# A change to a kernel

A Trainium2 kernel in raw Bass. Each change is traced through the code before it is run; then its result is given, and at the end why.

## The inputs

The reference program's inputs, by name, type and shape:

~~~text
L0_attn_x: float32 [16, 512, 256]
L0_attn_time_mix_k: float32 [1, 1, 256]
L0_attn_time_mix_v: float32 [1, 1, 256]
L0_attn_time_mix_r: float32 [1, 1, 256]
L0_attn_time_decay: float32 [16, 16]
L0_attn_time_first: float32 [16, 16]
L0_attn_Wk: float32 [256, 256]
L0_attn_Wv: float32 [256, 256]
L0_attn_Wr: float32 [256, 256]
L0_attn_Wo: float32 [256, 256]
L0_attn_ln_g: float32 [256]
L0_attn_ln_b: float32 [256]
L0_ffn_gate_weight: float32 [8, 256]
L0_ffn_w_gate: float32 [8, 128, 256]
L0_ffn_w_up: float32 [8, 128, 256]
L0_ffn_w_down: float32 [8, 256, 128]
L0_ffn_ws_gate: float32 [256, 256]
L0_ffn_ws_up: float32 [256, 256]
L0_ffn_ws_down: float32 [256, 256]
~~~

## The kernel

This version passes the check below. Parts that the changes do not touch are left out, as marked.

~~~python
from contextlib import ExitStack
import concourse.bass as bass
from concourse import mybir
F32 = mybir.dt.float32
F16 = mybir.dt.float16
U32 = mybir.dt.uint32
I32 = mybir.dt.int32
ALU = mybir.AluOpType
ACT = mybir.ActivationFunctionType
AX = mybir.AxisListType
P = 128
EPS = 1e-5
TOPK = 2
ROUTE_SCALE = 2.5
W_SCALE = 256.0
W_UNSCALE = 1.0 / W_SCALE
NSEQ, T, C = 16, 512, 256
NE, NSH = 8, 2
NCH = NSH + NE
KC, NT = C // P, T // P
# ... lines 21 to 26 left out
MOST = max(max(sizes) for sizes in SIZES.values())
# ... lines 28 to 33 left out
MIX_K, MIX_V, MIX_R, DECAY, FIRST, LN_G, LN_B = range(7)
N_ROWS, N_XT, N_XQ, N_Y, N_HID, N_XC = 3, 2, 3, 2, 2, 2
# ... lines 36 to 38 left out
SPLITS = ((0, NSH), (NSH, NSH + 4), (NSH + 4, NCH))
def group_of(f, s):
    return next(g for g in GROUPS[f] if s in MEMBERS[f, g])
# ... lines 42 to 48 stand in the diff
        self.tasks, self.after, self.urgency, self.begun, self.not_before = {}, {}, {}, {}, {}
        self.slow, self.active, self.window, self.beside = True, 0.0, 0, 0.0
        self.engines = {e: [] for e in ("pe", "act", "dve", "pool", "sp")}
    def add(self, engine, name, key, us, urgency, after=(), lag=0.1, not_before=0.0):
        self.tasks[name, key] = engine, us, lag
        self.not_before[name, key] = not_before
        self.after[name, key] = [a for a in after if a is not None]
        self.urgency[name, key] = urgency
# ... lines 57 to 169 left out
def schedule():
    plan = Plan()
    add = plan.add
# ... lines 173 to 191 left out
    for i, at in ((1, 2.0), (2, 24.0), (3, 40.0)):
# ... lines 193 to 204 left out
    def back(name, s, *more):
        return (name, (s - 1, *more)) if s > 0 else None
# ... lines 207 to 210 left out
    def rows_of(f, s, n, at):
# ... lines 212 to 225 left out
        add("dve", "places", (f, s), 1.0, at + 24,
            [("rank", (f, s)), ("y_places", (f, group_of(f, s) - 1)) if s > 0 and first_of(f, s) else None])
        for j in range(NT):
# ... lines 229 to 235 stand in the diff
        add("dve", "hidden_lo", key, 0.72, at + 4, [("hidden_hi", key)])
        add("pe", "down", key, 1.45, at + 5, [("hidden_lo", key)])
    def experts(f, g, at, gap):
# ... lines 239 to 241 left out
        add("pe", "table_turn", (f, g), 0.2, at - 18, [("table", (f, g))])
        add("dve", "table_out", (f, g), 0.2, at - 17, [("table_turn", (f, g))])
        add("dve", "y_places", (f, g), 1.6, at, [("table", (f, g)), ("places", rows[-1])])
# ... lines 245 to 251 stand in the diff
            add("act", "evac", key, 1.1, at + gap * q + 8, [("down", key)])
            add("sp", "y_store", (f, g, q), 0.6, at + gap * q + 9, [("evac", key)], lag=3.6)
    def gathered(f, s, at):
# ... lines 255 to 260 left out
    for s in range(NSEQ):
        at = a_at[s]
# ... lines 263 to 269 left out
        at = t_at[s]
        gathered("A", s, at - 14)
        moments("2", s, at, [("combine", ("A", s, h)) for h in range(HALVES)])
        add("act", "norm", ("2", s), 2.1, at + 5, [("rstd", ("2", s)), ("bonus", (s - 1, KC - 1)) if s else None])
# ... lines 274 to 281 stand in the diff
                + ([("kv_proj", (s, m - 1))] if m else []))
            add("act", "k_copy", (s, m), 0.62, at + 20 + 2 * m,
                [("kv_proj", (s, m)), back("scan_turn", s), back("o_lo", s)])
# ... lines 285 to 291 stand in the diff
            + [("r_copy", (s, m)) for m in range(KC)])
        add("pe", "scan_turn", (s,), 1.07, at + 30, [("receive", (s,))])
# ... lines 294 to 300 stand in the diff
        moments("3", s, at, [("out_resid", (s,))])
        rows_of("B", s, "3", at)
        gathered("B", s, b_at[MEMBERS["B", group_of("B", s)][-1]] + G_LAG + 12 * (s - MEMBERS["B", group_of("B", s)][0]))
        add("sp", "store", (s,), 0.6, at + 200, [("combine", ("B", s, h)) for h in range(HALVES)])
# ... lines 305 to 311 left out
        name, key = k
# ... lines 313 to 323 left out
    def frees(k):
        name, key = k
# ... lines 326 to 328 left out
            if done_of[taker, kind, b] == count:
                out.append((taker, kind, b))
        if name == "silu":
# ... lines 332 to 338 stand in the diff
        elif name == "kv":
            gone(("kv_proj", key), "bank", 1)
        elif name == "r_copy":
            gone(("r_proj", key[:1]), "bank", key[1])
        elif name in ("stats_o", "out_resid", "evac", "resid"):
            taker = {"stats_o": ("scan_turn", key), "out_resid": ("out_proj", key), "evac": ("down", key),
# ... lines 345 to 347 left out
        elif name in ("top2", "places", "table", "table_out", "o_scale", "o_center"):
# ... lines 349 to 367 left out
        name, key = k
# ... lines 369 to 381 left out
def program(nc, x, w_chunks, w_attn, w_router, channels, consts_in, xs, ys, out):
# ... lines 383 to 386 left out
        for name, key in tasks:
            seen[name] = nth[name, key] = seen.get(name, 0) + 1
    def val(name, *key, per=1, part=None):
        return (nth[name, key] - 1) * per + (per if part is None else part + 1)
# ... lines 391 to 398 left out
    with ExitStack() as ctx:
        def sb(name, shape, dt=F32):
            return ctx.enter_context(nc.sbuf_tensor(name, shape, dt))
        def sem(name):
            return ctx.enter_context(nc.semaphore(name))
# ... lines 404 to 414 stand in the diff
        decay = sb("decay", [P, KC])
        acc = sb("acc", [P, NSEQ, NT, C])
        w_stage = acc[:, NSEQ // 2:, :, :].rearrange("p s j c -> p (s j c)")[:, 0:NCH * CW]\
            .rearrange("p (c u n) -> p c u n", c=NCH, u=6)
        y_got = sb("y_got", [P, NT, TOPK, C])
        a_stage = y_got.rearrange("p j k c -> p (j k) c").rearrange("p (a k) c -> p a k c", a=4)
        r_sb = sb("r_sb", [P, KC, T])
# ... lines 422 to 427 left out
        xc_h = sb("xc_h", [P, N_XC, KC, T], F16)
        xc_l = sb("xc_l", [P, N_XC, KC, T], F16)
# ... lines 430 to 442 left out
        earlier = sb("earlier", [P, P], F16)
# ... lines 444 to 476 left out
        back = sb("back", [P, MOST * NT * TOPK])
# ... lines 478 to 505 left out
        w_hi_done, w_split = sem("w_hi_done"), sem("w_split")
# ... lines 507 to 524 left out
        total_done, table_step, table_done = sem("total_done"), sem("table_step"), sem("table_done")
        table_turned, table_out = sem("table_turned"), sem("table_out")
        first_added, combined = sem("first_added"), sem("combined")
# ... lines 528 to 533 stand in the diff
        received, scan_turned = sem("received"), sem("scan_turned")
        o_hi_done, o_lo_done, out_proj_done = sem("o_hi_done"), sem("o_lo_done"), sem("out_proj_done")
        out_resid_done = sem("out_resid_done")
        def released(name, key, b):
            if name == "gate_up":
                return (silu_done, gated_done)[b], chunk_no[key] + 1
            if name == "down":
                if key[0] == "E":
# ... lines 542 to 548 stand in the diff
                return r_copied, val("r_copy", *key, b)
            if name == "scan_turn":
                return stats_done["o"], val("stats_o", *key)
            if name == "out_proj":
                return out_resid_done, val("out_resid", *key, per=NT, part=2 * b + 1)
# ... lines 554 to 564 left out
        def bank_of(name, key, b):
            return has[(name, key), "out" if name == "down" else "bank"][b] + (N_BANKS if name == "down" else 0)
        block = ctx.enter_context(nc.Block())
        @block.sync
        def _(sp):
# ... lines 570 to 572 left out
            def load(s):
                if s >= NSEQ // 2:
                    sp.wait_ge(w_split, 4)
                if s >= 4:
                    sp.wait_ge(x_in[s % 4], 16 * (s // 4))
                sp.dma_start(acc[:, s], x_tok[s]).then_inc(x_in[s % 4], 16)
            def turn_rows(f, s):
                n = row_no[f, s]
                sp.wait_ge(row_hi_done, val("row_hi", f, s))
                sp.wait_ge(row_lo_done, val("row_lo", f, s))
                if n >= N_XT:
                    old = row_sets[n - N_XT]
                    sp.wait_ge(up_done, chunk_no["S", *old, NSH - 1] + 1)
                    sp.wait_ge(router_done, val("router", *old))
# ... lines 587 to 589 left out
            def tails(f, g):
                sp.wait_ge(table_done, val("table", f, g))
# ... lines 592 to 595 left out
                for e in range(NE):
                    sp.dma_start(to[bass.ds(at[e], P), :], zeros[:]).then_inc(tails_in, 16)
                sp.dma_start(to[NE * REGION:NE * REGION + P, :], zeros[:]).then_inc(tails_in, 16)
            def fetch(f, g, q):
                n = quad_no[f, g, q]
                if q == 0:
                    sp.wait_ge(table_out, val("table_out", f, g))
                    n_rows = row_no[f, MEMBERS[f, g][-1]] + 1
                    for b in range(N_ROWS):
                        sp.wait_ge(scattered[b], 16 * NT * TOPK * uses(n_rows, b, N_ROWS))
                    sp.wait_ge(tails_in, 16 * (NE + 1) * val("tails", f, g))
# ... lines 607 to 609 left out
                if n >= N_XQ:
                    sp.wait_ge(up_done, chunk_no["E", *quads[n - N_XQ]] + 1)
# ... lines 612 to 615 left out
            def y_store(f, g, q):
                n = quad_no[f, g, q]
                sp.wait_ge(evac_done, val("evac", "E", f, g, q, per=2))
                sp.dma_start(ys[f, g][4 * q * P:4 * (q + 1) * P, :].rearrange("(j p) c -> p j c", p=P),
                             y_sb[:, n % N_Y]).then_inc(y_stored[n % N_Y], 16)
            def store(s):
                sp.wait_ge(combined, max(val("combine", "B", s, h) for h in range(HALVES)))
# ... lines 623 to 639 left out
        def _(pool):
# ... lines 641 to 673 left out
            def scatter(f, s, j):
                n = row_no[f, s]
                pool.wait_ge(pos_done, val("places", f, s))
                pool.wait_ge(row_hi_done, val("row_hi", f, s))
# ... lines 678 to 684 left out
            def gather(f, s, h):
                n, g_no = got_by[h].index((f, s, h)), group_of(f, s)
                pool.wait_ge(y_placed, val("y_places", f, g_no))
# ... lines 688 to 692 left out
                else:
                    pool.wait_ge(w_split, 6)
# ... lines 695 to 711 left out
        def _(pe):
            expert_cols = {}
            def bank_free(name, key, b):
                old = had[(name, key), "out" if name == "down" else "bank"][b]
                if old:
                    (old_name, old_key), old_b = old
                    pe.wait_ge(*released(old_name, old_key, old_b))
                return bank_of(name, key, b)
            def gate_up(what, f, *which):
                key = (what, f, *which)
                if what == "S":
                    s, c = which
                    n = row_no[f, s]
                    if (f, s) == ("A", 0):
                        pe.wait_ge(w_split, 2)
                    pe.wait_ge(xt_in[n % N_XT], 64 * (n // N_XT + 1))
                    cols = slice(c * P, (c + 1) * P)
                    for b, done in ((0, gate_done), (1, up_done)):
                        bank = bank_free("gate_up", key, b)
                        for k in range(KC):
                            hi, lo = xt[:, n % N_XT, k, :], xt[:, n % N_XT, KC + k, :]
                            nc.tensor.matmul(ps[:, bank, :], w_hi[2 * k + b][:, cols], hi, start=(k == 0), stop=False)
                            nc.tensor.matmul(ps[:, bank, :], w_hi[2 * k + b][:, cols], lo, start=False, stop=False)
                            mm = nc.tensor.matmul(ps[:, bank, :], w_lo[2 * k + b][:, cols], hi, start=False,
                                                  stop=(k == KC - 1))
                        mm.then_inc(done, 1)
                    return
                g, q = which
                n = quad_no[f, g, q]
                if q == 0:
                    pe.wait_ge(w_split, 4)
                    pe.wait_ge(table_out, val("table_out", f, g))
# ... lines 744 to 754 stand in the diff
                    for j in range(4):
                        half = ps[:, bank, j * P:(j + 1) * P]
                        cols = bass.ds(first[j], P)
                        for k in range(KC):
                            hi = xq[:, n % N_XQ, k, j * P:(j + 1) * P]
                            lo = xq[:, n % N_XQ, KC + k, j * P:(j + 1) * P]
                            nc.tensor.matmul(half, w_hi[2 * k + b][:, cols], hi, start=(j == 0 and k == 0),
                                             stop=False, skip_group_check=True)
                            nc.tensor.matmul(half, w_hi[2 * k + b][:, cols], lo, start=False, stop=False,
                                             skip_group_check=True)
                            mm = nc.tensor.matmul(half, w_lo[2 * k + b][:, cols], hi, start=False,
                                                  stop=(j == 3 and k == KC - 1), skip_group_check=True)
                    mm.then_inc(done, 1)
            def down(what, f, *which):
# ... lines 769 to 772 left out
                first = what == "E" or which[1] == 0
# ... lines 774 to 779 left out
                for j in range(NT):
                    tok = slice(j * P, (j + 1) * P)
                    half = ps[:, out[j // 2], (j % 2) * C:(j % 2 + 1) * C].rearrange("p (h n) -> p h n", h=2)
                    cols = slice(which[1] * P, (which[1] + 1) * P) if what == "S" else bass.ds(expert_cols[key][j], P)
                    nc.tensor.matmul(half, hid_h[:, b, tok], w_hi[DOWN][:, :, cols], start=(first and j % 2 == 0),
                                     stop=False, skip_group_check=True)
                    nc.tensor.matmul(half, hid_l[:, b, tok], w_hi[DOWN][:, :, cols], start=False, stop=False,
                                     skip_group_check=True)
                    mm = nc.tensor.matmul(half, hid_h[:, b, tok], w_lo[DOWN][:, :, cols], start=False,
                                          stop=(last and j % 2 == 1), skip_group_check=True)
                mm.then_inc(down_done, 1)
            def router(f, s):
                n = row_no[f, s]
                pe.wait_ge(xt_in[n % N_XT], 64 * (n // N_XT + 1))
                if n == 0:
                    pe.wait_ge(w_split, 1)
                bank = bank_free("router", (f, s), 0)
                for j in range(NT):
                    tok = slice(j * P, (j + 1) * P)
                    cell = ps[:, bank, j * 2 * NE:(j + 1) * 2 * NE]
                    for k in range(KC):
# ... lines 801 to 803 left out
                        mm = nc.tensor.matmul(cell[:, 0:NE], xt[:, n % N_XT, KC + k, tok], r_both[:, k, 0, :],
                                              start=False, stop=(j == NT - 1 and k == KC - 1),
                                              skip_group_check=True)
                mm.then_inc(router_done, 1)
            def rank(f, s):
# ... lines 809 to 811 left out
                mm = nc.tensor.matmul(here, earlier[:], either[:], start=True, stop=False, skip_group_check=True)
                for j in range(NT - 1):
                    mm = nc.tensor.matmul(here[:, j + 1:, :], ones[:],
                                          either[:, j:j + 1, :].to_broadcast([P, NT - 1 - j, NE]),
                                          start=False, stop=False, skip_group_check=True)
                if not first_of(f, s):
                    pe.wait_ge(carry_done, val("choose", f, s - 1))
                    mm = nc.tensor.matmul(here, ones[:],
                                          carry[f][:, s % 2, :].unsqueeze(1).to_broadcast([P, NT, NE]),
                                          start=False, stop=True, skip_group_check=True)
                mm.then_inc(rank_done, 1)
# ... lines 823 to 833 left out
            def turn2(s):
                pe.wait_ge(norm_done["2"], s + 1)
                for m in range(KC):
                    bank = bank_free("turn2", (s,), m)
                    for j in range(NT):
                        mm = nc.tensor.transpose(ps[:, bank, j * P:(j + 1) * P],
                                                 norm2[:, j, m * P:(m + 1) * P], ident[:])
# ... lines 841 to 862 stand in the diff
                    pe.wait_ge(w_split, 5)
                pe.wait_ge(turn_hi_done, val("turn_hi", s, KC - 1))
                pe.wait_ge(turn_lo_done, val("turn_lo", s, KC - 1))
                for b, done in ((0, k_done), (1, v_done)):
# ... lines 867 to 875 stand in the diff
                    bank = bank_free("scan_turn", (s,), b)
                    for j in range(2):
                        for m in range(KC):
                            t0 = (2 * b + j) * P
                            mm = nc.tensor.transpose(ps[:, bank, j * C + m * P:j * C + (m + 1) * P],
                                                     state[:, m, t0:t0 + P], ident[:])
                mm.then_inc(scan_turned, 1)
            def out_proj(s):
                bank = [bank_free("out_proj", (s,), b) for b in range(2)]
                if s == 0:
                    pe.wait_ge(w_split, 6)
                pe.wait_ge(o_hi_done, s + 1)
                pe.wait_ge(o_lo_done, s + 1)
                for b in range(2):
                    for j in range(2):
                        tok = slice((2 * b + j) * P, (2 * b + j + 1) * P)
                        half = ps[:, bank[b], j * C:(j + 1) * C]
                        for k in range(KC):
                            nc.tensor.matmul(half, oh[:, k, tok], ao_hi[:, k, :], start=(k == 0 and j == 0),
                                             stop=False, skip_group_check=True)
                            nc.tensor.matmul(half, oh[:, k, tok], ao_lo[:, k, :], start=False, stop=False,
                                             skip_group_check=True)
                            mm = nc.tensor.matmul(half, ol[:, k, tok], ao_hi[:, k, :], start=False,
                                                  stop=(k == KC - 1 and j == 1), skip_group_check=True)
                    mm.then_inc(out_proj_done, 1)
            def o_bias_mm():
# ... lines 902 to 904 left out
                for k in range(KC):
                    mm = nc.tensor.matmul(ps[:, bank, 0:C], b_wide[:, k, :], a_stage[:, 3, k, :],
                                          start=(k == 0), stop=(k == KC - 1))
                mm.then_inc(bias_done, 1)
            def o_mean():
                bank = bank_free("o_mean", (), 0)
                pe.wait_ge(scaled_done, 1)
                for k in range(KC):
                    mm = nc.tensor.matmul(ps[:, bank, 0:C], ones32, a_stage[:, 3, k, :],
                                          start=(k == 0), stop=(k == KC - 1))
                mm.then_inc(mean_done, 1)
# ... lines 916 to 923 left out
        def _(act):
            act.dma_start(chan[:], channels).then_inc(chan_in, 16)
# ... lines 926 to 930 left out
            def split_hi(i, _):
                if i == 0:
                    act.wait_ge(router_in, 16)
                    nc.scalar.activation(r_both[:, :, 0, :], r_stage[:], ACT.Copy, scale=W_SCALE)\
                        .then_inc(w_hi_done, 1)
                elif i <= len(SPLITS):
                    first, last = SPLITS[i - 1]
                    act.wait_ge(w_in[i - 1], 16 * (last - first))
                    for p in range(DOWN):
                        nc.scalar.activation(w_hi[p][:, first * P:last * P].rearrange("p (c n) -> p c n", n=P),
                                             w_stage[:, first:last, p], ACT.Copy, scale=W_SCALE)
                    for half in range(2):
                        ins = nc.scalar.activation(
                            w_hi[DOWN][:, half, first * P:last * P].rearrange("p (c n) -> p c n", n=P),
                            w_stage[:, first:last, DOWN + half], ACT.Copy, scale=W_SCALE)
# ... lines 946 to 958 stand in the diff
            def silu(*key):
                i = chunk_no[key]
# ... lines 961 to 963 left out
                nc.scalar.activation(hid[:, i % N_HID, :], ps[:, bank_of("gate_up", key, 0), :], ACT.Silu,
                                     scale=W_UNSCALE).then_inc(silu_done, 1)
            def hidden_hi(*key):
# ... lines 967 to 970 left out
                nc.scalar.copy(hid_h[:, i % N_HID, :], hid[:, i % N_HID, :]).then_inc(hi_done, 1)
            def evac(*key):
# ... lines 973 to 976 left out
                for b in range(2):
                    nc.scalar.copy(y_sb[:, n % N_Y, 2 * b:2 * b + 2, :].rearrange("p j c -> p (j c)"),
                                   ps[:, bank_of("down", key, b), :]).then_inc(evac_done, 1)
            def norm(n, s):
                act.wait_ge(rstd_done[n], s + 1)
                to = norm2 if n == "2" else norm32
# ... lines 983 to 986 left out
                for j in range(NT):
                    ins = nc.scalar.activation(to[:, j, :], acc[:, s, j, :], ACT.Identity,
                                               bias=shift_t[n][:, j:j + 1], scale=rstd_t[n][:, j:j + 1])
                ins.then_inc(norm_done[n], 1)
            def row_hi(f, s):
# ... lines 992 to 994 left out
                    act.wait_ge(scattered[n % N_ROWS], 16 * NT * TOPK * (n // N_ROWS))
                nc.scalar.copy(rows[:, n % N_ROWS, :, 0:C], norm32[:]).then_inc(row_hi_done, 1)
# ... lines 997 to 1005 stand in the diff
                    act.wait_ge(scan_turned, s)
                    act.wait_ge(o_lo_done, s)
                nc.scalar.activation(k_sb[:, m, :], ps[:, bank_of("kv_proj", (s, m), 0), :], ACT.Copy,
# ... lines 1009 to 1016 stand in the diff
                act.wait_ge(received, s + 1)
                if s > 0:
                    act.wait_ge(out_proj_done, 2 * s)
                nc.scalar.copy(oh[:], state[:]).then_inc(o_hi_done, 1)
            def o_bias_out():
                act.wait_ge(bias_done, 1)
                nc.scalar.copy(o_bias[:], ps[:, bank_of("o_bias", (), 0), 0:C]).then_inc(bias_out, 1)
            act.wait_ge(const_set, 7)
# ... lines 1025 to 1032 stand in the diff
        def _(dve):
            v = nc.vector
            def split_lo(i, _):
                dve.wait_ge(w_hi_done, i + 1)
                def low(lo, full, hi):
                    return v.scalar_tensor_tensor(out=lo, in0=full, scalar=W_SCALE, in1=hi, op0=ALU.mult,
                                                  op1=ALU.subtract)
                if i == 0:
                    low(r_both[:, :, 1, :], r_stage[:], r_both[:, :, 0, :]).then_inc(w_split, 1)
                elif i <= len(SPLITS):
                    first, last = SPLITS[i - 1]
                    cols = slice(first * P, last * P)
                    for p in range(DOWN):
                        low(w_lo[p][:, cols].rearrange("p (c n) -> p c n", n=P), w_stage[:, first:last, p],
                            w_hi[p][:, cols].rearrange("p (c n) -> p c n", n=P))
                    for half in range(2):
                        ins = low(w_lo[DOWN][:, half, cols].rearrange("p (c n) -> p c n", n=P),
                                  w_stage[:, first:last, DOWN + half],
# ... lines 1051 to 1064 stand in the diff
                i = chunk_no[key]
                dve.wait_ge(up_done, i + 1)
                dve.wait_ge(silu_done, i + 1)
                v.scalar_tensor_tensor(out=hid[:, i % N_HID, :], in0=ps[:, bank_of("gate_up", key, 1), :],
                                       scalar=W_UNSCALE, in1=hid[:, i % N_HID, :], op0=ALU.mult,
                                       op1=ALU.mult).then_inc(gated_done, 1)
# ... lines 1071 to 1083 left out
            def combine(f, s, h):
# ... lines 1085 to 1088 left out
                for k in range(TOPK):
                    if k == 1:
                        dve.wait_ge(first_added, val("combine", f, s, h))
                    for j in range(2 * h, 2 * h + 2):
                        ins = v.scalar_tensor_tensor(out=acc[:, s, j, :], in0=y_got[:, j, k, :],
                                                     scalar=share[:, s, j, k:k + 1], in1=acc[:, s, j, :],
                                                     op0=ALU.mult, op1=ALU.add)
                    ins.then_inc((first_added, combined)[k], 1)
            def stats(n, s):
# ... lines 1098 to 1101 left out
                else:
                    dve.wait_ge(out_resid_done, val("out_resid", s, per=NT))
# ... lines 1104 to 1107 left out
                ins.then_inc(stats_done[n], 1)
# ... lines 1109 to 1113 left out
                ins.then_inc(moments_done[n], 1)
# ... lines 1115 to 1118 left out
            def stats_o(s):
# ... lines 1120 to 1125 left out
                ins.then_inc(stats_done["o"], 1)
# ... lines 1127 to 1131 left out
                ins.then_inc(moments_done["o"], 1)
                dve.wait_ge(moments_done["o"], s + 1)
                v.tensor_scalar(var_eps["o"][:], mean_var["o"][:, :, 1], EPS, W_SCALE * W_SCALE,
                                ALU.add, ALU.mult).then_inc(var_done["o"], 1)
            def row_lo(f, s):
                n = row_no[f, s]
                dve.wait_ge(row_hi_done, val("row_hi", f, s))
# ... lines 1139 to 1185 left out
            def weights(f, s):
# ... lines 1187 to 1197 left out
                v.scalar_tensor_tensor(out=share[:, s], in0=score[:], scalar=0.5 * ROUTE_SCALE * W_UNSCALE,
                                       in1=score_inv[:].unsqueeze(2).to_broadcast([P, NT, TOPK]),
                                       op0=ALU.mult, op1=ALU.mult).then_inc(weights_done, 1)
# ... lines 1201 to 1244 left out
            def y_places(f, g):
# ... lines 1246 to 1257 left out
                v.tensor_tensor(wide, wide, jump[:, 0:NE - 1].unsqueeze(1).to_broadcast(all_),
                                ALU.mult).then_inc(behind_step, 1)
# ... lines 1260 to 1262 left out
                v.tensor_tensor(y_pos[:, seqs[0]:seqs[-1] + 1].rearrange("p s j k -> p (s j k)"),
                                flat, summed, ALU.subtract).then_inc(y_placed, 1)
            def table_out_(f, g):
                dve.wait_ge(table_turned, val("table_turn", f, g))
                v.tensor_copy(tab[f, g][:], ps[0:2, bank_of("table_turn", (f, g), 0), 0:BLOCKS[f, g]])\
# ... lines 1268 to 1277 stand in the diff
                dve.wait_ge(turned2, 2 * s + 2)
                v.scalar_tensor_tensor(out=kv_sb[:, m, :], in0=ps[:, bank_of("kv_proj", (s, m), 1), :],
                                       scalar=W_UNSCALE, in1=k_sb[:, m, :], op0=ALU.mult, op1=ALU.mult)\
                    .then_inc(kv_done, 1)
            def scan(s, m):
                dve.wait_ge(kv_done, 2 * s + m + 1)
                v.tensor_tensor_scan(state[:, m, :], decay[:, m:m + 1].to_broadcast([P, T]), kv_sb[:, m, :],
                                     0.0, ALU.mult, ALU.add).then_inc(scan_done, 1)
            def bonus(s, m):
                dve.wait_ge(scan_done, 2 * s + m + 1)
                v.scalar_tensor_tensor(out=state[:, m, :], in0=kv_sb[:, m, :], scalar=chan[:, FIRST, m:m + 1],
                                       in1=state[:, m, :], op0=ALU.mult, op1=ALU.add).then_inc(bonus_done, 1)
            def receive(s):
                dve.wait_ge(bonus_done, 2 * s + 2)
                dve.wait_ge(r_copied, 2 * s + 2)
                v.tensor_tensor(state[:], state[:], r_sb[:], ALU.mult).then_inc(received, 1)
            def o_lo(s):
# ... lines 1295 to 1297 left out
                v.tensor_tensor(ol[:], state[:], oh[:], ALU.subtract).then_inc(o_lo_done, 1)
            def out_resid(s):
# ... lines 1300 to 1308 left out
            def o_scale():
                dve.wait_ge(bias_done, 1)
                for k in range(KC):
                    ins = v.tensor_scalar(a_stage[:, 3, k, :], a_stage[:, 3, k, :], chan[:, LN_G, k:k + 1],
                                          None, ALU.mult)
                ins.then_inc(scaled_done, 1)
            def o_center():
                dve.wait_ge(mean_done, 1)
                for k in range(KC):
                    ins = v.tensor_tensor(a_stage[:, 3, k, :], a_stage[:, 3, k, :],
                                          ps[:, bank_of("o_mean", (), 0), 0:C], ALU.subtract)
                ins.then_inc(centered, 1)
# ... lines 1321 to 1329 stand in the diff
            last_wide.then_inc(wide_done, 1)
# ... lines 1331 to 1337 stand in the diff
                do[name](*key)
def kernel(**inputs):
    import numpy as np
# ... lines 1341 to 1375 left out
    xs = {(f, g): nc.dram_tensor(f"xs{f}{g}", [X_ROWS, 2 * C], F16).ap() for f, g in BLOCKS}
# ... lines 1377 to 1380 left out
~~~

## The check

Each version is built for the chip and then run in the instruction-level simulator with its race detector on. The run must end, and the outputs must be finite and agree with the reference within bounds. A version can fail by a data race, a semaphore race, a deadlock, NaN or inf, wrong values, a read of memory that it has not written, or a refusal by the build. The simulator fills memory that was never written with NaN and refuses most reads of bytes that still belong to an earlier tile. The race detector takes semaphore waits and drains, with what follows from them, as order. Queue order serves between TensorE's matmuls and transposes, except in the row-tile case below; on another engine it does not order a compute instruction's write after an earlier compute instruction's read, whatever the distance. It also counts as data races, when nothing orders them, two engines on one PSUM bank and 32-partition quadrant, reads included; two matmuls from different row tiles of one tiling mode into one bank and quadrant; and two Pool instructions in which different Q7 cores both read or both write the same 16 partitions, the cores being counted from each operand's start partition. A wait on an engine's compute instruction covers its earlier compute instructions. Most reads of SBUF or PSUM bytes last written under another tensor's name are refused, padding included.

## Change 1, to the kernel above

~~~diff
--- before.py
+++ after.py
@@ -42,7 +42,7 @@
 def first_of(f, s):
     return MEMBERS[f, group_of(f, s)][0] == s
 class Plan:
-    WINDOW, FULL, BESIDE = 3.413, 0.75, 0.7
+    WINDOW, FULL, BESIDE = 3.413, 0.75, 0.9
     RINGS = ("xt", "xq", "rows", "hid", "y")
     BEHIND = {"top2": "weights", "choose": "places", "route_exp": "weights"}
     def __init__(self):
@@ -229,7 +229,7 @@
             add("pool", "scatter", (f, s, j), 2.4, at + 26, [("places", (f, s))], lag=2.5)
     def chunk(what, f, a, b, at, after):
         key = (what, f, a, b)
-        add("pe", "gate_up", key, 3.3 if what == "E" else 2.75, at, after)
+        add("pe", "gate_up", key, 3.0 if what == "E" else 2.75, at, after)
         add("act", "silu", key, 0.6, at + 1.5, [("gate_up", key)])
         add("dve", "gated", key, 0.7, at + 2, [("silu", key)])
         add("act", "hidden_hi", key, 0.63, at + 3, [("gated", key)])
@@ -245,7 +245,7 @@
         add("sp", "tails", (f, g), 5.2, at - 17, [("table", (f, g))], lag=2.0)
         scattered = [("scatter", (*fs, j)) for fs in rows for j in range(NT)]
         for q in range(QUADS[f, g]):
-            add("sp", "fetch", (f, g, q), 5.9, at - 10 + gap * q,
+            add("sp", "fetch", (f, g, q), 5.7, at - 10 + gap * q,
                 [("tails", (f, g)), ("table_out", (f, g))] + scattered, lag=1.8)
             key = ("E", f, g, q)
             chunk(*key, at + gap * q, [("fetch", (f, g, q)), ("w_lo", (3, 0))])
@@ -274,8 +274,8 @@
         add("pool", "bias", (s,), 2.5, at + 8, [("norm", ("2", s)), ("o_bias_out", ())])
         add("pe", "turn2", (s,), 1.05, at + 7, [("norm", ("2", s))])
         for m in range(KC):
-            add("act", "turn_hi", (s, m), 0.6, at + 9 + m, [("turn2", (s,))] + ([("r_proj", (s - N_XC,))] if s >= N_XC else []))
-            add("dve", "turn_lo", (s, m), 0.7, at + 10 + m, [("turn_hi", (s, m))])
+            add("act", "turn_hi", (s, m), 0.6, at + 9 + m, [("turn2", (s,))] + ([("kv_proj", (s - N_XC, KC - 1))] if s >= N_XC else []))
+            add("dve", "turn_lo", (s, m), 0.7, at + 10 + m, [("turn_hi", (s, m)), ("r_part", (s, m))])
         for m in range(KC):
             add("pe", "kv_proj", (s, m), 5.3, at + 13 + m,
                 [("turn_lo", (s, k)) for k in range(KC)] + [("w_lo", (4, 0))]
@@ -285,7 +285,13 @@
             add("dve", "kv", (s, m), 0.7, at + 21 + 2 * m, [("k_copy", (s, m))])
             add("dve", "scan", (s, m), 1.22, at + 22 + 2 * m, [("kv", (s, m))])
             add("dve", "bonus", (s, m), 0.77, at + 23 + 2 * m, [("scan", (s, m))])
-        add("pe", "r_proj", (s,), 5.3, at + 21, [("kv_proj", (s, KC - 1))])
+        for m in range(KC):
+            add("act", "r_part", (s, m), 0.6, at + 9.5 + m, [("turn2", (s,)), ("turn_hi", (s, m)), back("receive", s)])
+            add("dve", "r_mix", (s, m), 0.75, at + 14 + m, [("r_part", (s, m)), ("turn_lo", (s, m))])
+            add("act", "mix_hi", (s, m), 0.6, at + 15 + m, [("r_mix", (s, m)), back("r_proj", s)])
+            add("dve", "mix_lo", (s, m), 0.7, at + 16 + m, [("mix_hi", (s, m))])
+        add("pe", "r_proj", (s,), 2.65, at + 21,
+            [("kv_proj", (s, KC - 1))] + [("mix_lo", (s, m)) for m in range(KC)])
         for m in range(KC):
             add("act", "r_copy", (s, m), 0.62, at + 26, [("r_proj", (s,)), back("receive", s)])
         add("dve", "receive", (s,), 1.25, at + 28, [("bonus", (s, m)) for m in range(KC)]
@@ -294,7 +300,7 @@
         add("act", "o_hi", (s,), 1.05, at + 30, [("receive", (s,)), back("out_proj", s)])
         add("dve", "o_lo", (s,), 1.3, at + 31, [("o_hi", (s,))])
         add("dve", "stats_o", (s,), 2.1, at + 32, [("scan_turn", (s,)), back("rstd_o", s)])
-        add("pool", "rstd_o", (s,), 0.75, at + 34, [("stats_o", (s,)), back("out_resid", s)])
+        add("pool", "rstd_o", (s,), 1.1, at + 34, [("stats_o", (s,)), back("out_resid", s)])
         add("pe", "out_proj", (s,), 2.7, at + 33, [("o_lo", (s,)), ("o_hi", (s,)), ("w_lo", (5, 0))])
         add("dve", "out_resid", (s,), 1.75, at + 37, [("rstd_o", (s,)), ("out_proj", (s,)), ("bias", (s,))])
         at = b_at[s]
@@ -332,7 +338,7 @@
             gone(("gate_up", key), "bank", 0)
         elif name == "gated":
             gone(("gate_up", key), "bank", 1)
-        elif name == "turn_lo":
+        elif name == "r_mix":
             gone(("turn2", key[:1]), "bank", key[1])
         elif name == "k_copy":
             gone(("kv_proj", key), "bank", 0)
@@ -404,11 +410,14 @@
         ps = ctx.enter_context(nc.psum_tensor("ps", [P, 8, 512], F32))
         w_hi = [sb(f"w_hi{p}", [P, NCH * P], F16) for p in range(DOWN)] + [sb("wd_hi", [P, 2, NCH * P], F16)]
         w_lo = [sb(f"w_lo{p}", [P, NCH * P], F16) for p in range(DOWN)] + [sb("wd_lo", [P, 2, NCH * P], F16)]
-        a_hi = sb("a_hi", [P, 3, 2, KC, C], F16)
-        a_lo = sb("a_lo", [P, 3, 2, KC, C], F16)
+        a_hi = sb("a_hi", [P, 5, KC, C], F16)
+        a_lo = sb("a_lo", [P, 5, KC, C], F16)
+        r_h = sb("r_h", [P, KC, T], F16)
+        r_l = sb("r_l", [P, KC, T], F16)
         ao_hi = sb("ao_hi", [P, KC, C], F16)
         ao_lo = sb("ao_lo", [P, KC, C], F16)
-        mixing = sb("mixing", [P, 3, 2, KC])
+        mixing = sb("mixing", [P, 2, 2, KC])
+        less_mix = sb("less_mix", [P, KC])
         r_both = sb("r_both", [P, KC, 2, NE], F16)
         r_stage = sb("r_stage", [P, KC, NE])
         chan = sb("chan", [P, 7, KC])
@@ -528,6 +537,8 @@
         biased = sem("biased")
         turned2, turn_hi_done, turn_lo_done = sem("turned2"), sem("turn_hi_done"), sem("turn_lo_done")
         mixing_done = sem("mixing_done")
+        r_parted, r_mixed, mix_hi_done, mix_lo_done = (sem("r_parted"), sem("r_mixed"), sem("mix_hi_done"),
+                                                       sem("mix_lo_done"))
         k_done, v_done, r_done = sem("k_done"), sem("v_done"), sem("r_done")
         k_copied, r_copied = sem("k_copied"), sem("r_copied")
         kv_done, scan_done, bonus_done = sem("kv_done"), sem("scan_done"), sem("bonus_done")
@@ -542,7 +553,7 @@
                     return evac_done, val("evac", *key, per=2, part=b)
                 return resid_done, val("resid", *key[1:3], per=2, part=b)
             if name == "turn2":
-                return turn_lo_done, val("turn_lo", *key, b)
+                return r_mixed, val("r_mix", *key, b)
             if name == "kv_proj":
                 return (k_copied, kv_done)[b], val(("k_copy", "kv")[b], *key)
             if name == "r_proj":
@@ -744,11 +755,11 @@
                 first = nc.values_load_multi_w_load_instructions(
                     tab[f, g][1:2, 4 * q:4 * q + 4], engines=[mybir.EngineType.PE], min_val=NSH * P,
                     max_val=(NCH - 1) * P, skip_runtime_bounds_check_because="a count of at most seven")[1]
-                expert_cols[key] = first
                 for j in range(4):
                     for p in range(DOWN):
                         for w in (w_hi, w_lo):
                             nc.tensor.lower_ap(w[p][:, bass.ds(first[j], P)], for_matmul_weights=True)
+                expert_cols[key] = first
                 pe.wait_ge(xq_in[n % N_XQ], 64 * (n // N_XQ + 1))
                 for b, done in ((0, gate_done), (1, up_done)):
                     bank = bank_free("gate_up", key, b)
@@ -841,22 +852,15 @@
                     mm.then_inc(turned2, 1)
             def project(s, bank, which, m):
                 cols, n = slice(m * P, (m + 1) * P), s % N_XC
-                for k in range(KC):
-                    hi, lo = xc_h[:, n, k, :], xc_l[:, n, k, :]
-                    nc.tensor.matmul(ps[:, bank, :], a_hi[:, which, 0, k, cols], hi, start=(k == 0), stop=False,
-                                     skip_group_check=True)
-                    nc.tensor.matmul(ps[:, bank, :], a_hi[:, which, 0, k, cols], lo, start=False, stop=False,
-                                     skip_group_check=True)
-                    nc.tensor.matmul(ps[:, bank, :], a_lo[:, which, 0, k, cols], hi, start=False, stop=False,
-                                     skip_group_check=True)
-                for k in range(KC):
-                    hi, lo = xc_h[:, n, k, 0:T - 1], xc_l[:, n, k, 0:T - 1]
-                    nc.tensor.matmul(ps[:, bank, 1:T], a_hi[:, which, 1, k, cols], hi, start=False, stop=False,
-                                     skip_group_check=True)
-                    nc.tensor.matmul(ps[:, bank, 1:T], a_hi[:, which, 1, k, cols], lo, start=False, stop=False,
-                                     skip_group_check=True)
-                    mm = nc.tensor.matmul(ps[:, bank, 1:T], a_lo[:, which, 1, k, cols], hi, start=False,
-                                          stop=(k == KC - 1), skip_group_check=True)
+                for part, to, tok in ((0, ps[:, bank, :], slice(0, T)), (1, ps[:, bank, 1:T], slice(0, T - 1))):
+                    w = 2 * which + part
+                    for k in range(KC):
+                        hi, lo = xc_h[:, n, k, tok], xc_l[:, n, k, tok]
+                        nc.tensor.matmul(to, a_hi[:, w, k, cols], hi, start=(part == 0 and k == 0), stop=False,
+                                         skip_group_check=True)
+                        nc.tensor.matmul(to, a_hi[:, w, k, cols], lo, start=False, stop=False, skip_group_check=True)
+                        mm = nc.tensor.matmul(to, a_lo[:, w, k, cols], hi, start=False,
+                                              stop=(part == 1 and k == KC - 1), skip_group_check=True)
                 return mm
             def kv_proj(s, m):
                 if m == 0 and s == 0:
@@ -867,9 +871,16 @@
                     bank = bank_free("kv_proj", (s, m), b)
                     project(s, bank, b, m).then_inc(done, 1)
             def r_proj(s):
+                pe.wait_ge(mix_hi_done, val("mix_hi", s, KC - 1))
+                pe.wait_ge(mix_lo_done, val("mix_lo", s, KC - 1))
                 for m in range(KC):
-                    bank = bank_free("r_proj", (s,), m)
-                    project(s, bank, 2, m).then_inc(r_done, 1)
+                    bank, cols = bank_free("r_proj", (s,), m), slice(m * P, (m + 1) * P)
+                    for k in range(KC):
+                        nc.tensor.matmul(ps[:, bank, :], a_hi[:, 4, k, cols], r_h[:, k, :], start=(k == 0), stop=False)
+                        nc.tensor.matmul(ps[:, bank, :], a_hi[:, 4, k, cols], r_l[:, k, :], start=False, stop=False)
+                        mm = nc.tensor.matmul(ps[:, bank, :], a_lo[:, 4, k, cols], r_h[:, k, :], start=False,
+                                              stop=(k == KC - 1))
+                    mm.then_inc(r_done, 1)
             def scan_turn(s):
                 pe.wait_ge(received, s + 1)
                 for b in range(2):
@@ -946,13 +957,13 @@
                     ins.then_inc(w_hi_done, 1)
                 elif i == 4:
                     act.wait_ge(attn_in, 16)
-                    act.wait_ge(mixing_done, 2)
-                    for which in range(3):
+                    act.wait_ge(mixing_done, 3)
+                    for which in range(2):
                         for part in range(2):
                             for k in range(KC):
-                                ins = nc.scalar.activation(a_hi[:, which, part, k, :], a_stage[:, which, k, :], ACT.Copy,
-                                                           scale=mixing[:, which, part, k:k + 1])
-                    ins.then_inc(w_hi_done, 1)
+                                nc.scalar.activation(a_hi[:, 2 * which + part, k, :], a_stage[:, which, k, :], ACT.Copy,
+                                                     scale=mixing[:, which, part, k:k + 1])
+                    nc.scalar.activation(a_hi[:, 4], a_stage[:, 2], ACT.Copy, scale=W_SCALE).then_inc(w_hi_done, 1)
                 else:
                     act.wait_ge(centered, 1)
                     nc.scalar.activation(ao_hi[:], a_stage[:, 3], ACT.Copy, scale=W_SCALE).then_inc(w_hi_done, 1)
@@ -997,9 +1008,20 @@
             def turn_hi(s, m):
                 act.wait_ge(turned2, 2 * s + m + 1)
                 if s >= N_XC:
-                    act.wait_ge(r_done, 2 * (s - N_XC + 1))
+                    act.wait_ge(v_done, 2 * (s - N_XC + 1))
                 nc.scalar.copy(xc_h[:, s % N_XC, m, :], ps[:, bank_of("turn2", (s,), m), :])\
                     .then_inc(turn_hi_done, 1)
+            def r_part(s, m):
+                act.wait_ge(turned2, 2 * s + m + 1)
+                if s > 0:
+                    act.wait_ge(received, s)
+                nc.scalar.activation(r_sb[:, m, :], ps[:, bank_of("turn2", (s,), m), :], ACT.Copy,
+                                     scale=chan[:, MIX_R, m:m + 1]).then_inc(r_parted, 1)
+            def mix_hi(s, m):
+                act.wait_ge(r_mixed, val("r_mix", s, m))
+                if s > 0:
+                    act.wait_ge(r_done, 2 * s)
+                nc.scalar.copy(r_h[:, m, :], r_sb[:, m, :]).then_inc(mix_hi_done, 1)
             def k_copy(s, m):
                 act.wait_ge(k_done, 2 * s + m + 1)
                 if s > 0:
@@ -1009,8 +1031,7 @@
                                      scale=W_UNSCALE).then_inc(k_copied, 1)
             def r_copy(s, m):
                 act.wait_ge(r_done, 2 * s + m + 1)
-                if s > 0:
-                    act.wait_ge(received, s)
+                act.wait_ge(mix_lo_done, val("mix_lo", s, KC - 1))
                 nc.scalar.activation(r_sb[:, m, :], ps[:, bank_of("r_proj", (s,), m), :], ACT.Copy,
                                      scale=W_UNSCALE).then_inc(r_copied, 1)
             def o_hi(s):
@@ -1025,8 +1046,8 @@
             nc.scalar.activation(p_one[:, 0, 0:1], neg_half[:, 0:1], ACT.Silu)
             act.wait_ge(chan_in, 16)
             do = {"w_hi": split_hi, "silu": silu, "hidden_hi": hidden_hi, "evac": evac, "norm": norm,
-                  "row_hi": row_hi, "turn_hi": turn_hi, "k_copy": k_copy, "r_copy": r_copy,
-                  "o_hi": o_hi, "o_bias_out": o_bias_out}
+                  "row_hi": row_hi, "turn_hi": turn_hi, "k_copy": k_copy, "r_copy": r_copy, "r_part": r_part,
+                  "mix_hi": mix_hi, "o_hi": o_hi, "o_bias_out": o_bias_out}
             for name, key in order["act"]:
                 do[name](*key)
         @block.vector
@@ -1051,14 +1072,14 @@
                                   w_hi[DOWN][:, half, cols].rearrange("p (c n) -> p c n", n=P))
                     ins.then_inc(w_split, 1)
                 elif i == 4:
-                    for which in range(3):
+                    for which in range(2):
                         for part in range(2):
                             for k in range(KC):
-                                ins = v.scalar_tensor_tensor(
-                                    out=a_lo[:, which, part, k, :], in0=a_stage[:, which, k, :],
-                                    scalar=mixing[:, which, part, k:k + 1], in1=a_hi[:, which, part, k, :],
+                                v.scalar_tensor_tensor(
+                                    out=a_lo[:, 2 * which + part, k, :], in0=a_stage[:, which, k, :],
+                                    scalar=mixing[:, which, part, k:k + 1], in1=a_hi[:, 2 * which + part, k, :],
                                     op0=ALU.mult, op1=ALU.subtract)
-                    ins.then_inc(w_split, 1)
+                    low(a_lo[:, 4], a_stage[:, 2], a_hi[:, 4]).then_inc(w_split, 1)
                 else:
                     low(ao_lo[:], a_stage[:, 3], ao_hi[:]).then_inc(w_split, 1)
             def gated(*key):
@@ -1268,10 +1289,22 @@
                     .then_inc(table_out, 1)
             def turn_lo(s, m):
                 dve.wait_ge(turn_hi_done, val("turn_hi", s, m))
+                dve.wait_ge(r_parted, val("r_part", s, m))
                 if s >= N_XC:
-                    dve.wait_ge(r_done, 2 * (s - N_XC + 1))
+                    dve.wait_ge(v_done, 2 * (s - N_XC + 1))
                 v.tensor_tensor(xc_l[:, s % N_XC, m, :], ps[:, bank_of("turn2", (s,), m), :],
                                 xc_h[:, s % N_XC, m, :], ALU.subtract).then_inc(turn_lo_done, 1)
+            def r_mix(s, m):
+                dve.wait_ge(r_parted, val("r_part", s, m))
+                dve.wait_ge(turned2, 2 * s + m + 1)
+                v.scalar_tensor_tensor(out=r_sb[:, m, 1:T], in0=ps[:, bank_of("turn2", (s,), m), 0:T - 1],
+                                       scalar=less_mix[:, m:m + 1], in1=r_sb[:, m, 1:T], op0=ALU.mult,
+                                       op1=ALU.add).then_inc(r_mixed, 1)
+            def mix_lo(s, m):
+                dve.wait_ge(mix_hi_done, val("mix_hi", s, m))
+                if s > 0:
+                    dve.wait_ge(r_done, 2 * s)
+                v.tensor_tensor(r_l[:, m, :], r_sb[:, m, :], r_h[:, m, :], ALU.subtract).then_inc(mix_lo_done, 1)
             def kv(s, m):
                 dve.wait_ge(k_copied, 2 * s + m + 1)
                 dve.wait_ge(v_done, 2 * s + m + 1)
@@ -1321,9 +1354,10 @@
             dve.wait_ge(consts, 1)
             dve.wait_ge(consts_dma, 16 * 5)
             dve.wait_ge(chan_in, 16)
-            v.tensor_scalar(mixing[:, :, 0, :], chan[:, MIX_K:MIX_R + 1, :], W_SCALE, None, ALU.mult)\
+            v.tensor_scalar(less_mix[:], chan[:, MIX_R, :], -1.0, 1.0, ALU.mult, ALU.add).then_inc(mixing_done, 1)
+            v.tensor_scalar(mixing[:, :, 0, :], chan[:, MIX_K:MIX_R, :], W_SCALE, None, ALU.mult)\
                 .then_inc(mixing_done, 1)
-            v.tensor_scalar(mixing[:, :, 1, :], chan[:, MIX_K:MIX_R + 1, :], -W_SCALE, W_SCALE, ALU.mult, ALU.add)\
+            v.tensor_scalar(mixing[:, :, 1, :], chan[:, MIX_K:MIX_R, :], -W_SCALE, W_SCALE, ALU.mult, ALU.add)\
                 .then_inc(mixing_done, 1)
             for k in range(KC):
                 last_wide = v.tensor_copy(b_wide[:, k, :], chan[:, LN_B, k:k + 1].to_broadcast([P, P]))
@@ -1331,7 +1365,8 @@
             do = {"w_lo": split_lo, "gated": gated, "hidden_lo": hidden_lo, "resid": resid,
                   "combine": combine, "stats": stats, "stats_o": stats_o, "row_lo": row_lo, "top2": top2,
                   "choose": choose, "weights": weights, "places": places, "table": table,
-                  "table_out": table_out_, "y_places": y_places, "turn_lo": turn_lo, "kv": kv,
+                  "table_out": table_out_, "y_places": y_places, "turn_lo": turn_lo, "r_mix": r_mix,
+                  "mix_lo": mix_lo, "kv": kv,
                   "scan": scan, "bonus": bonus, "receive": receive, "o_lo": o_lo, "out_resid": out_resid,
                   "o_scale": o_scale, "o_center": o_center}
             for name, key in order["dve"]:
~~~

### Trace

Step 1. Hunks in the diff's order.
- `BESIDE` 0.7 to 0.9; costs of `gate_up`, `fetch`, `r_proj`, `rstd_o`: planner figures, so engine orders may move.
- `turn_hi` now follows `kv_proj(s-2, 1)`; `turn_lo` also follows `r_part`.
- New tasks `r_part`, `mix_hi` (act), `r_mix`, `mix_lo` (dve); `r_proj` follows the mix_lo pair.
- The turn2 bank is freed by `r_mix`, in the planner and in `released`.
- `a_hi`, `a_lo` become [P,5,KC,C]; new `r_h`, `r_l`, `less_mix`; `mixing` becomes [P,2,2,KC]; four semaphores.
- `expert_cols[key] = first` moves below a loop.
- `project` is refolded; `r_proj` has its own body.
- Weight splits, `turn_hi`, `turn_lo`, `r_copy`, the dispatch tables and the mixing preamble are altered.

Step 2. Arithmetic of the new r path. `r_part` writes mix·x into `r_sb[:, m, :]`. `r_mix` adds `less_mix` times PSUM columns 0..510 to `r_sb` columns 1..511. Column 0 keeps mix·x[0]. The old form had weights mix·256 on 0:T and (1-mix)·256 into 1:T, the same sum. `less_mix` is chan·(-1)+1. `a_hi[:, 4]` is 256·W and `r_copy` scales by W_UNSCALE. The three products hi·hi, hi·lo, lo·hi are kept, so the value agrees.

Step 3. Weight indices. With `w = 2 * which + part`, k uses 0 and 1, and v uses 2 and 3. The writer fills `2 * which + part` for which 0..1, plus 4 from `a_stage[:, 2]`. `chan[:, MIX_K:MIX_R, :]` is rows 0 and 1, [P,2,KC], matching `mixing[:, :, 0, :]`. All five slots are written before w_split 5, awaited before `kv_proj(0,0)`; r_proj(0) stands later on the PE queue. `low` computes 256·full - hi on [P,KC,C] shapes. These match.

Step 4. `mixing_done`: the preamble increments three times and act waits for 3. Does r_mix on dve read `less_mix` without a wait after its write? VectorE queue order does not make that read safe. The chain is moments "2" on dve, whose variance feeds rstd, then `act.wait_ge(rstd_done[n], s + 1)`, `pe.wait_ge(norm_done["2"], s + 1)`, and `dve.wait_ge(turned2, 2 * s + m + 1)` in r_mix. Those dve instructions come after the preamble, and a wait covers earlier ones. The inner rstd waits are left out, but the data flow needs them. Ordered.

Step 5. The turn2 bank of (s,m): readers are turn_hi and r_part on act, then turn_lo and r_mix on dve. Can act and dve meet in it? turn_lo waits `r_parted` at val("r_part", s, m); r_part is planned after turn_hi(s,m) on the same queue, so both act reads are finished. r_mix waits r_parted itself. m=0 and m=1 have different banks. PE's next writer waits r_mixed for (s,b); r_mix follows turn_lo in the plan, and through r_parted covers both act reads. No pair remains in this bank.

Step 6. `r_sb` through three trips. s=0: r_part writes; r_mix waits r_parted and updates in place on one identical range, with the shifted operand in PSUM; mix_hi waits r_mixed; mix_lo waits mix_hi_done, which also covers r_mix's write on its own engine. r_copy waits r_done 1 or 2 and `mix_lo_done` of m=1. s=7: r_part waits received 7, the receive of s=6, which itself waited r_copied 14. That orders the write after receive(6)'s read and the r_copy(6) writes. s=15 waits received 15. Dropping the received wait from r_copy leaves nothing open, since r_part(s) already held it earlier on act.

Step 7. Waits naming only m=1: r_proj and r_copy await mix_lo of KC-1. Could mix_lo(s,0) be planned after mix_lo(s,1)? The printed dependencies do not force it, but each link of m=0 is ready no later and has the smaller urgency (at+9 against at+10, 9.5 against 10.5, 10 against 11, 14 against 15, 15 against 16, 16 against 17). The `back("r_proj")` release reaches both together and the smaller urgency goes first. The picker's lines are left out; kv_proj rests on the same order for turn_lo. A small risk remains.

Step 8. `r_h`, `r_l` reuse. mix_hi(s) waits r_done 2s: r_proj(s-1) gives one increment per m, so 2s means both groups are complete. mix_lo(s-1) reads r_h; r_proj(s-1) waited mix_lo_done, so the overwrite on act follows it. mix_lo(s) also waits r_done 2s before writing r_l. At s=1 the value is 2, at s=15 it is 30.

Step 9. `xc_h`, `xc_l` with N_XC=2. At s=2 the wait is v_done 2, which is kv_proj(0,1)'s v group; at s=15 it is 28, for s=13. r_proj no longer reads xc, so v_done is the last reader's mark: the v projection follows the k projection in `for b, done`. dve's earlier read of xc_h in turn_lo(s-2) precedes kv_proj(s-2). Covered.

Step 10. Deadlock. turn2(s) banks now stay held until receive(s-1) permits r_part(s). receive(s-1) needs r_proj(s-1) with two banks. Every new runtime wait has a planner edge: received by `back("receive", s)`, r_done by `back("r_proj", s)` through mix_hi, v_done by the kv_proj edge, r_copy's mix_lo by r_proj. One consistent plan gives the queues, so a cycle would need the planner itself to starve of banks. gate_up pairs drain by silu and gated without this path, leaving room for r_proj. The bank picker is left out.

Step 11. Legality. r_part has PSUM input, fp32 SBUF output and a [P,1] scale. r_mix and turn_lo have one PSUM tensor input each. mix_lo has two SBUF inputs, both starting at partition 0, so the quadrant hazard that the Trainium skill's page "VectorE: DVE Perf Modes" describes does not arise. r_proj matmuls are fp16, 512 columns, one bank, start at k=0 and stop at k=1. `project` still starts only on part 0, k 0 over the full bank, so part 1 accumulates onto set bits.

Step 12. Space: r_h and r_l add 4096 bytes, the a_ arrays give back 2048, and mixing 16 against less_mix 8, about 2 KiB net per partition. The total cannot be formed. `expert_cols[key]` is still set before `down` reads it. All new names are in the dispatch tables. Whether a left-out line aliases r_sb is unseen.

Step 13. No fault is met in the printed lines. The riskiest new access is r_part's act read of the turn2 bank beside dve's turn_lo, closed by `dve.wait_ge(r_parted, val("r_part", s, m))`. The residual risks are the m order in step 7, space, and the unseen aliases. The forecast is a pass.

Verdict before the run: it passes the check (chance of passing: 85 in 100).

### Result

The version passed the check.

## Why change 1 passed

A near version failed with a data race:

~~~text
PsumBankConflict: PSUM bank conflict (core 0): DVE READ(ps) and the earlier Activation READ(ps) both use PSUM bank 5, partitions 0-31, and nothing orders them: the earlier instruction is Activation instruction #138 and engine DVE is only synchronized with Activation instructions through #136.
Prior Instruction I-24226 : ACT Activation wait:S[turned2]>=1 out=[dt.float32@r_sb_set:[[1024, 128], [1, 512]]] in=[dt.float32@ps_set+2560:[[4096, 128], [1, 512]], 0, dt.float32@chan_set+4:[[14, 128], [1, 1]], 0] func=ActivationFunctionType.Copy  update:S[r_parted]++1
[cut]
~~~

From that version to this one:

~~~diff
--- before.py
+++ after.py
@@ -276,5 +276,5 @@
         for m in range(KC):
             add("act", "turn_hi", (s, m), 0.6, at + 9 + m, [("turn2", (s,))] + ([("kv_proj", (s - N_XC, KC - 1))] if s >= N_XC else []))
-            add("dve", "turn_lo", (s, m), 0.7, at + 10 + m, [("turn_hi", (s, m))])
+            add("dve", "turn_lo", (s, m), 0.7, at + 10 + m, [("turn_hi", (s, m)), ("r_part", (s, m))])
         for m in range(KC):
             add("pe", "kv_proj", (s, m), 5.3, at + 13 + m,
@@ -287,5 +287,5 @@
             add("dve", "bonus", (s, m), 0.77, at + 23 + 2 * m, [("scan", (s, m))])
         for m in range(KC):
-            add("act", "r_part", (s, m), 0.6, at + 11 + m, [("turn2", (s,)), back("receive", s)])
+            add("act", "r_part", (s, m), 0.6, at + 9.5 + m, [("turn2", (s,)), ("turn_hi", (s, m)), back("receive", s)])
             add("dve", "r_mix", (s, m), 0.75, at + 14 + m, [("r_part", (s, m)), ("turn_lo", (s, m))])
             add("act", "mix_hi", (s, m), 0.6, at + 15 + m, [("r_mix", (s, m)), back("r_proj", s)])
@@ -1290,4 +1290,5 @@
             def turn_lo(s, m):
                 dve.wait_ge(turn_hi_done, val("turn_hi", s, m))
+                dve.wait_ge(r_parted, val("r_part", s, m))
                 if s >= N_XC:
                     dve.wait_ge(v_done, 2 * (s - N_XC + 1))
~~~

The easiest place to break is the `turn2` bank of one (s, m). Change 1 gives it a second Activation reader, `r_part`, beside the DVE readers `turn_lo` and `r_mix`. Two engines on one PSUM bank and quadrant conflict even when both only read; the check states this, and the Trainium skill's PSUM page reports such reads colliding on trn2.

`turn_lo` first waits `dve.wait_ge(r_parted, val("r_part", s, m))`. In the plan `r_part` follows `("turn_hi", (s, m))`, and `turn_lo` follows `("r_part", (s, m))`, so the wait covers both Activation reads and its producer is scheduled first. `r_mix` waits `r_parted` itself, and PE reuses the bank only after `r_mixed`.

The near version lacked that wait and those two planner edges, and it gave `r_part` the urgency `at + 11 + m`. Its message shows the Activation read at `ps_set+2560`, which is 5 × 512, bank 5. Its scale at `chan_set+4` is row `MIX_R` = 2, times KC = 2, plus m = 0, and it waits `turned2` >= 1: `r_part(0, 0)`, Activation instruction #138. DVE was synchronized only through #136. The DVE instruction is cut off; it is likely `turn_lo(0, 0)`, since `r_mix` already waited on `r_parted`.

The old kernel had only `turn_hi` on Activation there, and `turn_hi_done` was enough. Behaviour on a chip is not run.

The trace in hindsight. The forecast was right. Step 5 decided it: it asked whether act and dve can meet in the bank and closed it with the `r_parted` wait, which the near version lacked, plus the place of `turn_hi` before `r_part`, for which the near version had no planner edge. Step 7 rested on a guess about the left-out picker, step 10 on the unseen bank picker, step 12 on a total and aliases not printed, and step 4 on left-out rstd waits. The pass settles these for the schedule that was built: no refusal for space, no deadlock, no race from the m order, the `less_mix` read or an alias of `r_sb`.

To carry over. When a change gives a PSUM bank and quadrant a further reader on one engine while another engine reads it too, check that waits or drains, with what follows from them, order the two one way or the other, even for reads (here `turn_lo` waits on the new reader's semaphore), and that the planner places the awaited reader before that wait.
